# A change to a kernel

A Trainium2 kernel in raw Bass. Each change is traced through the code before it is run; then its result is given, and at the end why.

## The inputs

The reference program's inputs, by name, type and shape:

~~~text
x: float32 [2, 1024, 256]
ctx_1024: float32 [2, 77, 256]
L0_attn_ln_w: float32 [256]
L0_attn_ln_b: float32 [256]
L0_attn_in_proj_w: float32 [1160, 256]
L0_attn_conv_w: float32 [640, 1, 4]
L0_attn_conv_b: float32 [640]
L0_attn_dt_bias: float32 [8]
L0_attn_A_log: float32 [8]
L0_attn_D_skip: float32 [8]
L0_attn_norm_w: float32 [512]
L0_attn_out_proj_w: float32 [256, 512]
L0_ffn_gate_w: float32 [64, 256]
L0_ffn_gate_b: float32 [64]
L0_ffn_w1: float32 [64, 176, 256]
L0_ffn_w2: float32 [64, 256, 176]
L0_ffn_w3: float32 [64, 176, 256]
L0_ffn_ws1: float32 [352, 256]
L0_ffn_ws2: float32 [256, 352]
L0_ffn_ws3: float32 [352, 256]
~~~

## The kernel

This version passes the check below. Parts that the changes do not touch are left out, as marked.

~~~python
from contextlib import ExitStack
import numpy as np
import concourse.bass as bass
from concourse import mybir
F32 = mybir.dt.float32
I32 = mybir.dt.int32
U32 = mybir.dt.uint32
BF16 = mybir.dt.bfloat16
ALU = mybir.AluOpType
ACT = mybir.ActivationFunctionType
AX = mybir.AxisListType
P = 128
TOKENS, D = 2048, 256
SEQ = 1024
KD = D // P
TILES = 4
GROUP = TILES * P
GROUPS = TOKENS // GROUP
INNER, STATE, HEADS, HEAD = 512, 64, 8, 64
CONV_DIM, TAPS = INNER + 2 * STATE, 4
CB = CONV_DIM // P
PROJ = 2 * INNER + 2 * STATE + HEADS
CTX = 77
EXPERTS, TOP, CAP, FF = 64, 6, 128, 176
SHARED = 2 * FF
SB = [(0, 128), (128, 256), (256, SHARED)]
EPS = 1e-5
RING, BUF = 8, 4
PEEL = TOP + 1
TAIL = FF - P
W_UP = 2 * P + P // 2 + TAIL
# ... lines 32 to 35 left out
C_ID, C_LE, C_LT, C_ONE, C_IOTA, C_TOK, C_CARRY, C_PART, C_KEY = 0, 128, 256, 384, 512, 576, 592, 596, 600
# ... lines 37 to 57 left out
        self.sem, self.per, self.unit, self.ahead = ctx.enter_context(nc.semaphore(name)), per, unit, ahead
    def of(self, g, k=None):
        return (g * self.per + (self.per if k is None else k)) * self.unit
# ... lines 61 to 63 left out
def decoder_layer(nc, x, cst, picks, lnwb, w_in, conv_w, conv_b, rows8, skip_w, norm_w, w_out, ctx_in, ctx_t,
                  gate_t, gate_b, w_main, w_tail, ws1, ws3, ws2, out):
    ROW = D + EXPERTS + 1
    TOK = ROW - 1
    rows_dram = nc.dram_tensor("expert_rows", ((EXPERTS + 1) * CAP, ROW), F32, kind="Internal").ap()
    acc = nc.dram_tensor("second_sum", (TOKENS, D), F32, kind="Internal").ap()
# ... lines 70 to 72 left out
    TH = TILES * HEADS
    FILLS = 2 * TILES + CB + 2 * TILES + 1
    LIST = EXPERTS + RING
    with ExitStack() as ctx:
        def sb(name, shape, dt=F32):
# ... lines 78 to 83 stand in the diff
        ident, le, lt, ones = (cs[:, c:c + P] for c in (C_ID, C_LE, C_LT, C_ONE))
        iota = cs[:, C_IOTA:C_IOTA + EXPERTS]
        lt_b = sb("lt_b", [P, P], BF16)
        ones_b = sb("ones_b", [P, P], BF16)
        pick_s = sb("pick_s", [3 * TH, TH, P], BF16)
        lnwb_s = sb("lnwb_s", [P, 2, KD])
        w_in_s = sb("w_in_s", [P, KD, PROJ])
        conv_w_s = sb("conv_w_s", [P, CB, TAPS])
        conv_b_s = sb("conv_b_s", [P, CB])
# ... lines 93 to 99 stand in the diff
        gate_b_s = sb("gate_b_s", [P, EXPERTS])
        ws1_s = sb("ws1_s", [P, KD, SHARED])
        ws3_s = sb("ws3_s", [P, KD, SHARED])
        ws2_s = sb("ws2_s", [P, len(SB), D])
        minus_half = sb("minus_half", [P, TILES])
        blank = sb("blank", [P, ROW])
        x_s = sb("x_s", [P, TILES, D])
        y1 = sb("y1", [P, TILES, D])
        res = sb("res", [P, TILES, D])
        xh = sb("xh", [P, TILES, D])
        stats = sb("stats", [P, 4, TILES, 6])
        mv = sb("mv", [P, 4, TILES, 2])
# ... lines 112 to 118 stand in the diff
        dt_v, dt_abs, dt_u, dt_den, dt_s, dt_q, dt_p, dt_relu = (
# ... lines 120 to 148 stand in the diff
        exp_sum = sb("exp_sum", [P, 2, TILES])
        inv_sum = sb("inv_sum", [P, 2, TILES])
        probs = sb("probs", [P, TILES, CTX])
        probs_t = sb("probs_t", [CTX, TILES, P])
        x2 = sb("x2", [P, TILES, D])
        xf = sb("xf", [P, 2, TILES, ROW])
        xf_t = sb("xf_t", [P, KD, GROUP])
# ... lines 156 to 164 left out
        hs = sb("hs", [P, len(SB), GROUP])
        o_s = sb("o_s", [P, TILES, D])
        e_num = sb("e_num", [EXPERTS, 4])
        e_hot = sb("e_hot", [EXPERTS, EXPERTS])
        e_list = sb("e_list", [1, 2 * LIST + 1])
# ... lines 170 to 187 stand in the diff
        hx = over(xdt, BUF * 2 * P, [P, BUF, 2, P])
        yo = over(zs, 0, [P, BUF, D])
        def up_weights(q, k, n):
            lo = k * W_UP + n * P
            return w_ring[q][:, lo:lo + (P if n < 2 else W_UP - 2 * P)]
# ... lines 193 to 201 left out
        s_wout = signal("s_wout", INNER // P + 1)
# ... lines 203 to 209 left out
        s_res = signal("s_res", 1)
# ... lines 211 to 218 stand in the diff
        s_raw = signal("s_raw", CB)
        s_tap = signal("s_tap", CB * (TAPS - 1))
        s_conv = signal("s_conv", CB)
        c_moved = signal("c_moved", 1, 16)
# ... lines 223 to 225 left out
        s_poly = signal("s_poly", len(ATANH) + 1)
# ... lines 227 to 240 stand in the diff
        m_rows = signal("m_rows", 2 * TILES)
        s_drop = signal("s_drop", 2 * TILES)
        s_decay = signal("s_decay", 2 * TILES)
        s_m = signal("s_m", TILES)
        m_y = signal("m_y", TILES)
        m_off = signal("m_off", TILES)
# ... lines 247 to 259 stand in the diff
        t_var = signal("t_var", 3)
        t_rstd = signal("t_rstd", 3)
# ... lines 262 to 294 left out
        s_hs = signal("s_hs", len(SB))
        s_hm = signal("s_hm", len(SB))
        m_sh = signal("m_sh", TILES)
        s_o = signal("s_o", TILES)
# ... lines 299 to 315 left out
        flat = "p t h -> p (t h)"
        TURNS = EXPERTS // RING
        def heads(ap):
            return ap.unsqueeze(2).to_broadcast([ap.shape[0], HEADS, HEAD])
        def per_head(ap):
# ... lines 321 to 326 stand in the diff
            return C[t // 2][:, t % 2 * EXPERTS:(t % 2 + 1) * EXPERTS]
        def rank(t):
            return C[t // 2][:, D + t % 2 * EXPERTS:D + (t % 2 + 1) * EXPERTS]
# ... lines 330 to 334 left out
        class Step:
            def __init__(self, turn, j):
                self.turn, self.j = turn, j
            def of(self, sig, back=0):
                n = self.j + 1 - back
                return n * sig.per * sig.unit if self.turn is None else (self.turn * RING + n) * (sig.per * sig.unit)
# ... lines 341 to 351 left out
            def pair(self, sig, back):
# ... lines 353 to 476 left out
        def _(pool):
# ... lines 478 to 481 left out
            def inverse_root(slot, src, scale, g, var, done, k):
                pool.tensor_scalar(var_eps[:, slot, :], src, scale, EPS, ALU.mult, ALU.add).then_inc(var.sem, 1)
                pool.wait_ge(var.sem, var.of(g, k))
                pool.tensor_tensor(rstd[:, slot, :], var_eps[:, slot, :], minus_half[:], ALU.pow).then_inc(done.sem, 1)
# ... lines 486 to 513 left out
            def scan(g):
                def decayed_input(t):
                    if t == 0:
                        pool.wait_ge(s_ecum.sem, s_ecum.of(g))
                    pool.wait_ge(s_xdt.sem, s_xdt.of(g, t + 1))
                    if g and t == 0:
                        pool.wait_ge(m_state.sem, m_state.of(g - 1))
                    pool.tensor_tensor(per_head(xdec[:, t, :]), per_head(xdt[:, t, :]),
# ... lines 522 to 529 stand in the diff
                    pool.tensor_tensor(per_head(state[:, t + 1, :]), per_head(state[:, t, :]),
                                       heads(e_tot[0:STATE, t, :]), ALU.mult).then_inc(s_sdec.sem, 1)
# ... lines 532 to 539 left out
                gate(TILES - 1)
# ... lines 541 to 548 stand in the diff
                    residual(f)
# ... lines 550 to 553 left out
                inverse_root(4, mv[:, 3, :, 1], 1.0, g, t_var, t_rstd, 3)
# ... lines 555 to 560 left out
            def add_rows(step):
                rows, index, b = yo[:, step.buf(-1), :], tab_s[:, step.buf(-1), :], step.odd(-1)
# ... lines 563 to 584 left out
        def _(act):
            act.wait_ge(s_weights.sem, s_weights.of(0))
            act.activation(neg_a[:], rows8_s[:, 1, :], ACT.Exp).then_inc(s_exp_a.sem, 1)
            def channels(g):
                for t in range(TILES):
# ... lines 590 to 592 left out
                    for k in range(KD):
                        ins = act.activation(xnt[:, k, t * P:(t + 1) * P], DD[t % 2][:, k * P:(k + 1) * P],
# ... lines 595 to 603 stand in the diff
                act.wait_ge(m_x.sem, m_x.of(g, c + 1))
                if g and c == 0:
                    act.wait_ge(m_y.sem, m_y.of(g - 1))
                if g and c == 0:
                    act.wait_ge(c_moved.sem, c_moved.of(g - 1))
                act.activation(raw[:, c, TAPS - 1:], DD[c % 2][:], ACT.Copy)
                act.activation(conv[:, c, :], DD[c % 2][:], ACT.Identity,
                               scale=conv_w_s[:, c, TAPS - 1:TAPS], bias=conv_b_s[:, c:c + 1]).then_inc(s_raw.sem, 1)
# ... lines 612 to 626 stand in the diff
                act.activation(b_tok[:].rearrange("p t n -> p (t n)"), C[0][:, 0:TILES * STATE], ACT.Copy).then_inc(s_btok.sem, 1)
            def front(g):
# ... lines 629 to 633 left out
                conv_act(g, 1)
# ... lines 635 to 669 stand in the diff
                def softmax(t):
                    if t % 2 == 0:
                        act.wait_ge(s_max.sem, s_max.of(g, t // 2 * 2 + 2))
                    act.activation(probs[:, t, :], score(t), ACT.Exp,
                                   bias=neg_max[:, 0, t:t + 1], accum_out=exp_sum[:, 0, t:t + 1]).then_inc(s_probs.sem, 1)
                for t in range(TILES):
# ... lines 676 to 678 left out
                    act.activation(xl_t[:, t % 2].rearrange("p k c -> p (k c)"), B[t % 2][:, 0:D], ACT.Copy).then_inc(s_xlt.sem, 1)
# ... lines 680 to 693 left out
            def route_exp(g):
                for t in range(TILES):
                    if t % 2 == 0:
                        act.wait_ge(s_max.sem, s_max.of(g, TILES + t // 2 * 2 + 2))
                    act.activation(xf[:, g % 2, t, D:TOK], logit(t), ACT.Exp,
                                   bias=neg_max[:, 1, t:t + 1], accum_out=exp_sum[:, 1, t:t + 1]).then_inc(s_elg.sem, 1)
            def shared_act(g, n):
                lo, hi = SB[n]
# ... lines 702 to 705 left out
            def tail_and_front(g, f):
# ... lines 707 to 721 left out
                if f is not None:
                    conv_act(f, 2)
                shared_act(g, 0)
                if f is not None:
# ... lines 726 to 731 stand in the diff
                    token_major(f)
            rounds(front, scan, tail_and_front)
            act.wait_ge(s_elist.sem, s_elist.of(0))
            n_active = number_of(act, slice(2 * LIST, 2 * LIST + 1), EXPERTS, 1)
# ... lines 736 to 754 left out
        def _(dve):
# ... lines 756 to 815 left out
            def dt_after(g):
# ... lines 817 to 831 left out
                dve.scalar_tensor_tensor(out=dt_p[:], in0=dt_p[:], scalar=1.0, in1=dt_s[:],
                                         op0=ALU.add, op1=ALU.mult).then_inc(s_poly.sem, 1)
                dve.wait_ge(s_poly.sem, s_poly.of(g))
                dve.wait_ge(s_dtv.sem, s_dtv.of(g))
                dve.scalar_tensor_tensor(out=dt[:].rearrange(flat), in0=dt_p[:], scalar=2.0,
                                         in1=dt_relu[:], op0=ALU.mult, op1=ALU.add).then_inc(s_dt.sem, 1)
                dve.wait_ge(s_dt.sem, s_dt.of(g, 1))
                if g == 0:
                    dve.wait_ge(s_wout.sem, s_wout.of(0))
# ... lines 841 to 851 stand in the diff
                first_norm(g)
# ... lines 853 to 857 left out
                dve.tensor_scalar(neg_a[:], neg_a[:], -1.0, None, ALU.mult).then_inc(s_wout.sem, 1)
# ... lines 859 to 866 stand in the diff
                conv_taps(g, 1)
                dt_before(g)
                conv_taps(g, 2)
# ... lines 870 to 875 stand in the diff
                if g:
# ... lines 877 to 895 stand in the diff
                if g * GROUP % SEQ == 0:
                    dve.memset(state[:, 0, :], 0.0).then_inc(s_state.sem, 1)
                else:
                    dve.tensor_copy(state[:, 0, :], state[:, TILES, :]).then_inc(s_state.sem, 1)
                dve.wait_ge(m_g.sem, m_g.of(g))
# ... lines 901 to 935 stand in the diff
                for t in range(TILES):
                    if t % 2 == 0:
                        dve.wait_ge(m_out.sem, m_out.of(g, t // 2 * 2 + 2))
                    if g and t == 0:
                        dve.wait_ge(s_xl.sem, s_xl.of(g - 1))
                    dve.scalar_tensor_tensor(out=x1[:, t, :], in0=half_bank(A, t),
                                             scalar=rstd[:, 2, t:t + 1], in1=res[:, t, :],
                                             op0=ALU.mult, op1=ALU.add).then_inc(s_x1.sem, 1)
# ... lines 944 to 998 left out
            def shared_mult(g, n):
                lo, hi = SB[n]
# ... lines 1001 to 1004 left out
            def place(g):
# ... lines 1006 to 1018 left out
                for t in range(TILES):
                    dve.wait_ge(s_order.sem, s_order.of(g, t + 1))
                    dve.tensor_scalar(slot_i[:, g % 2, t, :], top_key[:, t, :], -1.0, float(KEY), ALU.mult, ALU.add).then_inc(s_slot.sem, 1)
            def layer_out(g, tiles):
                for t in tiles:
# ... lines 1024 to 1026 left out
                        dve.wait_ge(o_out.sem, o_out.of(g - 1))
                    dve.tensor_tensor(o_s[:, t, :], half_bank(C, t % 2), x2[:, t, :], ALU.add).then_inc(s_o.sem, 1)
# ... lines 1029 to 1034 stand in the diff
                norm_stats(2, x1, g, s_x1, t_stats, t_mv, 0)
                if g:
                    dve.wait_ge(t_xl.sem, t_xl.of(g - 1))
                normed(xl, x1, 2, 3, g, t_rstd, 2, s_xl)
                if f is not None:
                    conv_taps(f, 2)
                attention_max(g)
                if f is not None:
# ... lines 1043 to 1056 left out
                if f is not None:
# ... lines 1058 to 1060 left out
                if f is not None:
                    conv_taps(f, 4)
# ... lines 1063 to 1068 stand in the diff
                    shared_mult(g, 1)
                    shared_mult(g, 2)
# ... lines 1071 to 1074 left out
            dve.tensor_scalar(active, A[0][0:EXPERTS, 0:1], 1.0, None, ALU.min).then_inc(s_elist.sem, 1)
            dve.wait_ge(m_cnt.sem, m_cnt.of(0, 2))
            dve.tensor_copy(e_rank, A[1][0:EXPERTS, 0:1]).then_inc(s_elist.sem, 1)
# ... lines 1078 to 1125 left out
        def _(pe):
            def blocks(src, dst, n):
                for k in range(n):
                    ins = pe.transpose(dst[:, k * P:(k + 1) * P], src[:, k * P:(k + 1) * P], ident)
                return ins
            def turn_in(g):
                if g == 0:
                    pe.wait_ge(s_const.sem, s_const.of(0))
                for t in range(TILES):
                    pe.wait_ge(s_xh.sem, s_xh.of(g, t + 1))
                    if g and t == 0:
                        pe.wait_ge(s_drop.sem, s_drop.of(g - 1))
# ... lines 1138 to 1155 stand in the diff
                if c == 0:
# ... lines 1157 to 1159 left out
                for k in range(KD):
                    ins = pe.matmul(DD[c % 2][:], w_in_s[:, k, INNER + c * P:INNER + (c + 1) * P],
                                    xnt[:, k, :], start=(k == 0), stop=(k == KD - 1))
                ins.then_inc(m_x.sem, 1)
            def project_dt(g):
                pe.wait_ge(s_raw.sem, s_raw.of(g, CB - 1))
                for t in range(TILES):
                    for k in range(KD):
                        ins = pe.matmul(DD[1][:, t * HEADS:(t + 1) * HEADS], xnt[:, k, t * P:(t + 1) * P],
                                        w_in_s[:, k, PROJ - HEADS:], start=(k == 0), stop=(k == KD - 1))
                ins.then_inc(m_dt.sem, 1)
            def token_major(g):
                pe.wait_ge(s_z.sem, s_z.of(g))
                for t in range(TILES):
# ... lines 1174 to 1180 stand in the diff
                pe.wait_ge(s_conv.sem, s_conv.of(g))
                if g:
                    pe.wait_ge(s_fits.sem, s_fits.of(g - 1))
                for t in range(TILES):
                    ins = pe.transpose(C[0][:, t * STATE:(t + 1) * STATE], conv[0:STATE, CB - 1, t * P:(t + 1) * P],
                                       ident[0:STATE, 0:STATE])
                ins.then_inc(t_b.sem, 1)
# ... lines 1188 to 1195 left out
            def scan_in(g):
# ... lines 1197 to 1199 left out
                pe.matmul(C[1][:, TH:2 * TH], ones, a_all, start=True, stop=True).then_inc(m_cum.sem, 1)
                pe.matmul(C[1][0:TH, 2 * TH:2 * TH + P], a_all, le, start=True, stop=True).then_inc(m_cum.sem, 1)
                pe.wait_ge(c_moved.sem, c_moved.of(g))
                pe.wait_ge(s_btok.sem, s_btok.of(g))
                for t in range(TILES):
                    ins = pe.matmul(C[0][:, t * P:(t + 1) * P], conv[0:STATE, CB - 1, t * P:(t + 1) * P],
                                    c_t[:, t * P:(t + 1) * P], start=True, stop=True)
                ins.then_inc(m_g.sem, 1)
            def scan(g):
                def rows(t):
# ... lines 1210 to 1216 stand in the diff
                            h = t * HEADS + half * (HEADS // 2) + j
                            ins = pe.matmul(DD[half][:, j * P:(j + 1) * P], pick_s[:, h, :], cum_parts[:],
                                            start=True, stop=True)
# ... lines 1220 to 1282 stand in the diff
                    pe.wait_ge(s_xl.sem, s_xl.of(g, t + 1))
                    blocks(xl[:, t, :], B[t % 2], KD).then_inc(t_xl.sem, 1)
                turn_xl(0)
                for t in range(TILES):
# ... lines 1287 to 1295 left out
                    for k in range(KD):
                        ins = pe.matmul(score(t), xl_t[:, t % 2, k, :], ctx_t_s[:, k, :],
# ... lines 1298 to 1318 left out
            def logits(g):
                for t in range(TILES):
                    if t >= 2:
                        pe.wait_ge(s_xft.sem, s_xft.of(g, t + 1))
                    for k in range(KD):
                        ins = pe.matmul(logit(t), xf_t[:, k, t * P:(t + 1) * P], gate_s[:, k, :],
# ... lines 1325 to 1355 left out
            def shared_out(g, tiles):
                if g:
                    pe.wait_ge(s_hm.sem, s_hm.of(g))
                if g:
                    pe.wait_ge(s_fits.sem, s_fits.of(g))
                pe.wait_ge(s_gm.sem, s_gm.of(min(g + 1, GROUPS - 1)))
                if tiles[0]:
                    pe.wait_ge(s_o.sem, s_o.of(g, tiles[0]))
                for t in tiles:
                    for n, (lo, hi) in enumerate(SB):
                        ins = pe.matmul(half_bank(C, t % 2), hs[0:hi - lo, n, t * P:(t + 1) * P],
                                        ws2_s[0:hi - lo, n, :], start=(n == 0), stop=(n == len(SB) - 1))
                    ins.then_inc(m_sh.sem, 1)
# ... lines 1369 to 1491 left out
~~~

## The check

Each version is built for the chip and then run in the instruction-level simulator with its race detector on. The run must end, and the outputs must be finite and agree with the reference within bounds. A version can fail by a data race, a semaphore race, a deadlock, NaN or inf, wrong values, a read of memory that it has not written, or a refusal by the build. The simulator fills memory that was never written with NaN and refuses most reads of bytes that still belong to an earlier tile.

## Change 1, to the kernel above

~~~diff
--- before.py
+++ after.py
@@ -78,6 +78,13 @@
             return ctx.enter_context(nc.sbuf_tensor(name, shape, dt))
         def signal(name, per, unit=1, ahead=0):
             return Signal(nc, ctx, name, per, unit, ahead)
+        def over(tensor, start, shape):
+            axes = " ".join("abc"[:len(tensor.shape) - 1])
+            flat = tensor[:].rearrange(f"p {axes} -> p ({axes})")
+            size = int(np.prod(shape[1:]))
+            names = " ".join("abcd"[:len(shape) - 1])
+            return flat[0:shape[0], start:start + size].rearrange(f"p ({names}) -> p {names}",
+                                                                  **dict(zip("abcd", shape[1:])))
         bank = [ctx.enter_context(nc.psum_tensor(f"bank{i}", [P, 512], F32)) for i in range(8)]
         A, B, C, DD = bank[0:2], bank[2:4], bank[4:6], bank[6:8]
         cs = sb("cs", [P, C_ALL])
@@ -93,7 +100,6 @@
         rows8_s = sb("rows8_s", [P, 2, HEADS])
         neg_a = sb("neg_a", [P, HEADS])
         skip_w_s = sb("skip_w_s", [P, INNER // P])
-        skip_diag = sb("skip_diag", [P, INNER // P, P])
         norm_w_s = sb("norm_w_s", [P, INNER // P])
         w_out_s = sb("w_out_s", [P, INNER // P, D])
         gate_s = sb("gate_s", [P, KD, EXPERTS])
@@ -112,7 +118,7 @@
         var_eps = sb("var_eps", [P, 5, TILES])
         rstd = sb("rstd", [P, 5, TILES])
         xnt = sb("xnt", [P, KD, GROUP])
-        zs = sb("zs", [P, TILES, INNER])
+        zs = sb("zs", [P, INNER // P, GROUP])
         raw = sb("raw", [P, CB, GROUP + TAPS - 1])
         conv = sb("conv", [P, CB, GROUP])
         c_t = sb("c_t", [STATE, GROUP])
@@ -120,29 +126,27 @@
             sb(f"dt_{n}", [P, TH]) for n in ("v", "abs", "u", "den", "s", "q", "p", "relu"))
         dt = sb("dt", [P, TILES, HEADS])
         a_s = sb("a_s", [P, TILES, HEADS])
-        xs = sb("xs", [P, TILES, INNER])
+        skipped = sb("skipped", [P, INNER // P, GROUP])
         b_tok = sb("b_tok", [P, TILES, STATE])
         xdt = sb("xdt", [P, TILES, INNER])
-        cum = sb("cum", [P, TILES, HEADS])
+        minus_cum = sb("minus_cum", [P, TILES, HEADS])
         to_end = sb("to_end", [P, TILES, HEADS])
-        e_cum = sb("e_cum", [P, TILES, HEADS])
-        e_end = sb("e_end", [P, TILES, HEADS])
+        e_end = to_end
         e_tot = sb("e_tot", [P, TILES, HEADS])
         cum_parts = sb("cum_parts", [3 * TH, P], BF16)
         cum_mid = sb("cum_mid", [TH, P], BF16)
-        cum_rest = sb("cum_rest", [TH, 2, P])
+        cum_rest = sb("cum_rest", [TH, P])
         xdec = sb("xdec", [P, TILES, INNER])
         gm = sb("gm", [P, TILES, P])
         m_s = sb("m_s", [P, TILES, HEADS, P])
         state = sb("state", [STATE, TILES + 1, INNER])
-        y_off = sb("y_off", [P, TILES, INNER])
-        yg = y_off
-        square = sb("square", [P, INNER], BF16)
-        sumsq = sb("sumsq", [P, TILES])
-        yg_t = sb("yg_t", [P, 2, INNER // P, P])
+        c_dec = sb("c_dec", [STATE, 2, HEADS, P])
+        y_t = sb("y_t", [P, INNER // P, GROUP])
         x1 = sb("x1", [P, TILES, D])
         xl = sb("xl", [P, TILES, D])
         xl_t = sb("xl_t", [P, 2, KD, P])
+        square = over(xl, 0, [P, 2, INNER // P, P])
+        sq_sum = over(xl_t, 0, [P, TILES, P])
         ctx_s = sb("ctx_s", [CTX, D])
         ctx_t_s = sb("ctx_t_s", [P, KD, CTX])
         neg_max = sb("neg_max", [P, 2, TILES])
@@ -170,18 +174,11 @@
         e_list_i = sb("e_list_i", [1, 2 * LIST + 1], I32)
         weight = sb("weight", [P, BUF])
         tab_s = sb("tab_s", [P, BUF, 1], I32)
-        def over(tensor, start, shape):
-            axes = " ".join("abc"[:len(tensor.shape) - 1])
-            flat = tensor[:].rearrange(f"p {axes} -> p ({axes})")
-            size = int(np.prod(shape[1:]))
-            names = " ".join("abcd"[:len(shape) - 1])
-            return flat[0:shape[0], start:start + size].rearrange(f"p ({names}) -> p {names}",
-                                                                  **dict(zip("abcd", shape[1:])))
         w_a = over(m_s, 0, [P, 4, W_ROW])
         w_b, w_c = over(raw, 0, [P, 2, W_ROW]), over(conv, 0, [P, 2, W_ROW])
         w_ring = [w_a[:, 0], w_a[:, 1], w_a[:, 2], w_a[:, 3], w_b[:, 0], w_b[:, 1], w_c[:, 0], w_c[:, 1]]
-        w_last = over(xs, 0, [TAIL, RING, D])
-        rows_a, rows_b = over(y_off, 0, [P, 6, ROW]), over(xdec, 0, [P, 2, ROW])
+        w_last = over(skipped, 0, [TAIL, RING, D])
+        rows_a, rows_b = over(y_t, 0, [P, 6, ROW]), over(xdec, 0, [P, 2, ROW])
         xb = [rows_a[:, q] for q in range(6)] + [rows_b[:, 0], rows_b[:, 1]]
         xb_t = over(xdec, 2 * ROW, [P, BUF, KD, P])
         h1 = over(xdt, 0, [P, BUF, 2, P])
@@ -211,8 +208,8 @@
         s_xh = signal("s_xh", TILES)
         t_xh = signal("t_xh", TILES)
         s_xnt = signal("s_xnt", TILES)
-        m_z = signal("m_z", TILES)
-        s_z = signal("s_z", TILES)
+        m_z = signal("m_z", INNER // P)
+        s_z = signal("s_z", INNER // P)
         m_dt = signal("m_dt", 1)
         m_x = signal("m_x", CB)
         s_halo = signal("s_halo", 1)
@@ -227,14 +224,13 @@
         s_dt = signal("s_dt", 2)
         t_x = signal("t_x", TILES)
         t_b = signal("t_b", 1)
-        s_xs = signal("s_xs", TILES)
+        s_skip = signal("s_skip", INNER // P)
         s_btok = signal("s_btok", 1)
         s_xdt = signal("s_xdt", TILES)
         m_cum = signal("m_cum", 3)
         s_cum = signal("s_cum", 2)
         s_parts = signal("s_parts", 6)
-        s_ecum = signal("s_ecum", 3)
-        s_diag = signal("s_diag", INNER // P)
+        s_ecum = signal("s_ecum", 2)
         s_xdec = signal("s_xdec", TILES)
         m_g = signal("m_g", 1)
         s_gm = signal("s_gm", 1)
@@ -247,13 +243,13 @@
         m_state = signal("m_state", TILES)
         s_sdec = signal("s_sdec", TILES)
         s_state = signal("s_state", TILES + 1)
-        s_yoff = signal("s_yoff", TILES)
+        s_cdec = signal("s_cdec", TILES)
         s_ysum = signal("s_ysum", TILES)
         s_yg = signal("s_yg", TILES)
         ctx_loaded = signal("ctx_loaded", 2, 16)
-        s_sumsq = signal("s_sumsq", TILES)
-        t_yg = signal("t_yg", TILES)
-        s_ygt = signal("s_ygt", TILES)
+        s_square = signal("s_square", TILES)
+        s_sqsum = signal("s_sqsum", TILES)
+        m_sumsq = signal("m_sumsq", 1)
         m_out = signal("m_out", TILES)
         t_stats = signal("t_stats", 2 * TILES)
         t_mv = signal("t_mv", 2 * TILES)
@@ -321,6 +317,11 @@
             return ap.rearrange("p (h c) -> p h c", h=HEADS)
         def half_bank(banks, t):
             return banks[t // 2][:, t % 2 * D:(t % 2 + 1) * D]
+        def of_tile(rows, t):
+            return rows[:, :, t * P:(t + 1) * P]
+        def by_chunk(ap):
+            return ap.rearrange("p (c l) -> p c l", l=P)
+        sumsq = C[0][:, 508:512]
         def score(t):
             return C[t // 2][:, t % 2 * P:t % 2 * P + CTX]
         def logit(t):
@@ -522,8 +523,8 @@
                                        heads(e_end[:, t, :]), ALU.mult).then_inc(s_xdec.sem, 1)
                 def gate(t):
                     pool.wait_ge(s_ysum.sem, s_ysum.of(g, t + 1))
-                    pool.wait_ge(s_z.sem, s_z.of(g, t + 1))
-                    pool.tensor_tensor(yg[:, t, :], yg[:, t, :], zs[:, t, :], ALU.mult).then_inc(s_yg.sem, 1)
+                    pool.wait_ge(s_z.sem, s_z.of(g))
+                    pool.tensor_tensor(of_tile(y_t, t), of_tile(y_t, t), of_tile(zs, t), ALU.mult).then_inc(s_yg.sem, 1)
                 decayed_input(0)
                 for t in range(TILES):
                     pool.wait_ge(s_state.sem, s_state.of(g, t + 1))
@@ -541,8 +542,8 @@
             def tail_and_front(g, f):
                 done = 0 if f is not None else 2 * (TILES - 1)
                 scatter(g - 1, range(done, done + TOP))
-                pool.wait_ge(s_sumsq.sem, s_sumsq.of(g))
-                inverse_root(2, sumsq[:], 1.0 / INNER, g, t_var, t_rstd, 1)
+                pool.wait_ge(t_var.sem, t_var.of(g, 1))
+                pool.tensor_tensor(rstd[:, 2, :], var_eps[:, 2, :], minus_half[:], ALU.pow).then_inc(t_rstd.sem, 1)
                 pool.wait_ge(t_mv.sem, t_mv.of(g, TILES))
                 inverse_root(3, mv[:, 2, :, 1], 1.0, g, t_var, t_rstd, 2)
                 if f is not None:
@@ -595,9 +596,9 @@
                                              ACT.Identity, scale=lnwb_s[:, 0, k:k + 1], bias=lnwb_s[:, 1, k:k + 1])
                     ins.then_inc(s_xnt.sem, 1)
             def gate_z(g):
-                for t in range(TILES):
-                    act.wait_ge(m_z.sem, m_z.of(g, t + 1))
-                    act.activation(zs[:, t, :], DD[t % 2][:], ACT.Silu).then_inc(s_z.sem, 1)
+                for c in range(INNER // P):
+                    act.wait_ge(m_z.sem, m_z.of(g, c + 1))
+                    act.activation(zs[:, c, :], DD[c % 2][:], ACT.Silu).then_inc(s_z.sem, 1)
             def raw_x(g, c):
                 if c == 0:
                     act.wait_ge(s_halo.sem, s_halo.of(g))
@@ -612,15 +613,17 @@
             def conv_act(g, c):
                 act.wait_ge(s_tap.sem, s_tap.of(g, (TAPS - 1) * (c + 1)))
                 act.activation(conv[:, c, :], conv[:, c, :], ACT.Silu).then_inc(s_conv.sem, 1)
+            def skip(g):
+                for c in range(INNER // P):
+                    act.wait_ge(s_conv.sem, s_conv.of(g, c + 1))
+                    if g and c == 0:
+                        act.wait_ge(s_ysum.sem, s_ysum.of(g - 1))
+                    act.activation(skipped[:, c, :], conv[:, c, :], ACT.Identity,
+                                   scale=skip_w_s[:, c:c + 1]).then_inc(s_skip.sem, 1)
             def small_exp(g):
                 act.wait_ge(s_dtv.sem, s_dtv.of(g, 2))
                 act.activation(dt_u[:], dt_abs[:], ACT.Exp, scale=-1.0).then_inc(s_u.sem, 1)
             def token_major(g):
-                for t in range(TILES):
-                    act.wait_ge(t_x.sem, t_x.of(g, t + 1))
-                    if g and t == 0:
-                        act.wait_ge(s_xdt.sem, s_xdt.of(g - 1))
-                    act.activation(xs[:, t, :], DD[t % 2][:], ACT.Copy).then_inc(s_xs.sem, 1)
                 act.wait_ge(t_b.sem, t_b.of(g))
                 if g:
                     act.wait_ge(m_state.sem, m_state.of(g - 1))
@@ -635,35 +638,34 @@
                 gate_z(g)
                 for c in range(2, CB):
                     conv_act(g, c)
+                skip(g)
                 token_major(g)
             def scan(g):
                 act.wait_ge(s_cum.sem, s_cum.of(g))
                 act.wait_ge(m_cum.sem, m_cum.of(g))
-                act.activation(e_cum[:].rearrange(flat), cum[:].rearrange(flat), ACT.Exp).then_inc(s_ecum.sem, 1)
                 act.activation(e_end[:].rearrange(flat), to_end[:].rearrange(flat), ACT.Exp).then_inc(s_ecum.sem, 1)
                 act.activation(e_tot[:].rearrange(flat), C[1][:, TH:2 * TH], ACT.Exp).then_inc(s_ecum.sem, 1)
                 for t in range(TILES):
+                    if t >= 2:
+                        act.wait_ge(m_off.sem, m_off.of(g, t - 1))
+                    elif g and t == 0:
+                        act.wait_ge(m_off.sem, m_off.of(g - 1))
                     for half in range(2):
                         act.wait_ge(m_rows.sem, m_rows.of(g, 2 * t + half + 1))
+                        some = slice(half * (HEADS // 2), (half + 1) * (HEADS // 2))
+                        act.activation(c_dec[:, t % 2, some, :], DD[half][0:STATE, :].rearrange("p (h l) -> p h l", l=P),
+                                       ACT.Exp).then_inc(s_decay.sem, 1)
                         for j in range(HEADS // 2):
                             h = half * (HEADS // 2) + j
-                            ins = act.activation(m_s[:, t, h, :], DD[half][:, j * P:(j + 1) * P], ACT.Relu,
-                                                 scale=-1.0, bias=cum[:, t, h:h + 1])
+                            ins = act.activation(m_s[:, t, h, :], DD[half][:, j * P:(j + 1) * P], ACT.Exp,
+                                                 bias=minus_cum[:, t, h:h + 1])
                         ins.then_inc(s_drop.sem, 1)
-                    for half in range(2):
-                        act.wait_ge(s_drop.sem, s_drop.of(g, 2 * t + half + 1))
-                        pair = m_s[:, t, half * (HEADS // 2):(half + 1) * (HEADS // 2), :]
-                        act.activation(pair, pair, ACT.Exp, scale=-1.0).then_inc(s_decay.sem, 1)
             def out_side(g, f):
                 for t in range(TILES):
-                    act.wait_ge(t_yg.sem, t_yg.of(g, t + 1))
+                    act.wait_ge(s_yg.sem, s_yg.of(g, t + 1))
                     if t >= 2:
-                        act.wait_ge(m_out.sem, m_out.of(g, t - 1))
-                    act.activation(yg_t[:, t % 2].rearrange("p k c -> p (k c)"), B[t % 2][:], ACT.Copy).then_inc(s_ygt.sem, 1)
-                    act.wait_ge(s_yg.sem, s_yg.of(g, t + 1))
-                    if g or t:
-                        act.wait_ge(s_sumsq.sem, s_sumsq.of(g, t))
-                    act.activation(square[:], yg[:, t, :], ACT.Square, accum_out=sumsq[:, t:t + 1]).then_inc(s_sumsq.sem, 1)
+                        act.wait_ge(s_sqsum.sem, s_sqsum.of(g, t - 1))
+                    act.activation(square[:, t % 2], of_tile(y_t, t), ACT.Square).then_inc(s_square.sem, 1)
                     if f is not None and t < 2:
                         raw_x(f, t)
             def attention(g):
@@ -726,6 +728,7 @@
                     conv_act(f, 3)
                 shared_act(g, 1)
                 if f is not None:
+                    skip(f)
                     conv_act(f, 4)
                 shared_act(g, 2)
                 if f is not None:
@@ -841,11 +844,13 @@
                 dve.tensor_tensor(a_s[:], dt[:], neg_a[:].unsqueeze(1).to_broadcast([P, TILES, HEADS]),
                                   ALU.mult).then_inc(s_dt.sem, 1)
             def inputs(g):
-                for t in range(TILES):
-                    dve.wait_ge(s_xs.sem, s_xs.of(g, t + 1))
+                dve.wait_ge(s_dt.sem, s_dt.of(g, 1))
+                for t in range(TILES):
+                    dve.wait_ge(t_x.sem, t_x.of(g, t + 1))
                     if g and t == 0:
                         dve.wait_ge(s_xdec.sem, s_xdec.of(g - 1))
-                    dve.tensor_tensor(per_head(xdt[:, t, :]), per_head(xs[:, t, :]), heads(dt[:, t, :]),
+                        dve.wait_ge(m_y.sem, m_y.of(g - 1))
+                    dve.tensor_tensor(per_head(xdt[:, t, :]), per_head(DD[t % 2][:]), heads(dt[:, t, :]),
                                       ALU.mult).then_inc(s_xdt.sem, 1)
             def front(g):
                 halo(g)
@@ -859,8 +864,6 @@
                 for k in range(INNER // P):
                     dve.tensor_scalar(w_out_s[:, k, :], w_out_s[:, k, :], norm_w_s[:, k:k + 1], None,
                                       ALU.mult).then_inc(s_wout.sem, 1)
-                for c in range(INNER // P):
-                    dve.tensor_scalar(skip_diag[:, c, :], ident, skip_w_s[:, c:c + 1], None, ALU.mult).then_inc(s_diag.sem, 1)
                 dve.tensor_copy(lt_b[:], lt).then_inc(s_small.sem, 1)
                 dve.tensor_copy(ones_b[:], ones).then_inc(s_small.sem, 1)
                 conv_taps(g, 0)
@@ -870,6 +873,7 @@
                 conv_taps(g, 3)
                 conv_taps(g, 4)
                 dt_after(g)
+                inputs(g)
                 scan_in(g)
             def scan_in(g):
                 dve.wait_ge(m_cum.sem, m_cum.of(g))
@@ -877,19 +881,21 @@
                     dve.wait_ge(m_rows.sem, m_rows.of(g - 1))
                 rows = C[1][0:TH, 2 * TH:2 * TH + P]
                 dve.tensor_copy(cum_parts[0:TH, :], rows).then_inc(s_parts.sem, 1)
-                dve.tensor_copy(cum[:].rearrange(flat), C[1][:, 0:TH]).then_inc(s_cum.sem, 1)
+                dve.tensor_scalar(minus_cum[:].rearrange(flat), C[1][:, 0:TH], -1.0, None, ALU.mult).then_inc(s_cum.sem, 1)
                 dve.wait_ge(s_parts.sem, s_parts.of(g, 1))
-                dve.tensor_tensor(cum_rest[:, 0, :], rows, cum_parts[0:TH, :], ALU.subtract).then_inc(s_parts.sem, 1)
+                dve.tensor_tensor(cum_rest[:], rows, cum_parts[0:TH, :], ALU.subtract).then_inc(s_parts.sem, 1)
                 dve.wait_ge(s_cum.sem, s_cum.of(g, 1))
-                dve.tensor_tensor(to_end[:].rearrange(flat), C[1][:, TH:2 * TH], cum[:].rearrange(flat),
-                                  ALU.subtract).then_inc(s_cum.sem, 1)
+                if g:
+                    dve.wait_ge(s_xdec.sem, s_xdec.of(g - 1))
+                dve.tensor_tensor(to_end[:].rearrange(flat), C[1][:, TH:2 * TH], minus_cum[:].rearrange(flat),
+                                  ALU.add).then_inc(s_cum.sem, 1)
                 dve.wait_ge(s_parts.sem, s_parts.of(g, 2))
-                dve.tensor_copy(cum_mid[:], cum_rest[:, 0, :]).then_inc(s_parts.sem, 1)
+                dve.tensor_copy(cum_mid[:], cum_rest[:]).then_inc(s_parts.sem, 1)
                 dve.wait_ge(s_parts.sem, s_parts.of(g, 3))
-                dve.tensor_tensor(cum_rest[:, 1, :], cum_rest[:, 0, :], cum_mid[:], ALU.subtract).then_inc(s_parts.sem, 1)
+                dve.tensor_tensor(cum_rest[:], cum_rest[:], cum_mid[:], ALU.subtract).then_inc(s_parts.sem, 1)
                 dve.tensor_copy(cum_parts[TH:2 * TH, :], cum_mid[:]).then_inc(s_parts.sem, 1)
                 dve.wait_ge(s_parts.sem, s_parts.of(g, 4))
-                dve.tensor_copy(cum_parts[2 * TH:3 * TH, :], cum_rest[:, 1, :]).then_inc(s_parts.sem, 1)
+                dve.tensor_copy(cum_parts[2 * TH:3 * TH, :], cum_rest[:]).then_inc(s_parts.sem, 1)
             def scan(g):
                 if g:
                     dve.wait_ge(s_state.sem, s_state.of(g - 1))
@@ -901,35 +907,42 @@
                 dve.tensor_tensor(gm[:], C[0][:].rearrange("p (t l) -> p t l", t=TILES),
                                   le.unsqueeze(1).to_broadcast([P, TILES, P]), ALU.mult).then_inc(s_gm.sem, 1)
                 dve.wait_ge(s_gm.sem, s_gm.of(g))
-                inputs(g)
-                def add_inter(t):
+                dve.wait_ge(c_moved.sem, c_moved.of(g))
+                def add_skip(t):
                     dve.wait_ge(m_y.sem, m_y.of(g, t + 1))
-                    dve.wait_ge(s_yoff.sem, s_yoff.of(g, t + 1))
-                    dve.tensor_tensor(yg[:, t, :], B[t % 2][:], y_off[:, t, :], ALU.add).then_inc(s_ysum.sem, 1)
+                    if t == 0:
+                        dve.wait_ge(s_skip.sem, s_skip.of(g))
+                    if g and t == 0:
+                        dve.wait_ge(m_out.sem, m_out.of(g - 1))
+                        dve.wait_ge(s_square.sem, s_square.of(g - 1))
+                    dve.tensor_tensor(of_tile(y_t, t), by_chunk(B[t % 2][:]), of_tile(skipped, t), ALU.add).then_inc(s_ysum.sem, 1)
                 for t in range(TILES):
                     dve.wait_ge(s_decay.sem, s_decay.of(g, 2 * t + 2))
-                    dve.tensor_tensor(m_s[:, t], m_s[:, t],
-                                      gm[:, t, :].unsqueeze(1).to_broadcast([P, HEADS, P]), ALU.mult).then_inc(s_m.sem, 1)
+                    dve.tensor_tensor(c_dec[:, t % 2], c_dec[:, t % 2],
+                                      c_t[:, t * P:(t + 1) * P].unsqueeze(1).to_broadcast([STATE, HEADS, P]),
+                                      ALU.mult).then_inc(s_cdec.sem, 1)
+                    dve.wait_ge(s_drop.sem, s_drop.of(g, 2 * t + 2))
+                    dve.scalar_tensor_tensor(out=m_s[:, t], in0=m_s[:, t], scalar=1.0,
+                                             in1=gm[:, t, :].unsqueeze(1).to_broadcast([P, HEADS, P]),
+                                             op0=ALU.min, op1=ALU.mult).then_inc(s_m.sem, 1)
                     dve.wait_ge(m_state.sem, m_state.of(g, t + 1))
                     dve.wait_ge(s_sdec.sem, s_sdec.of(g, t + 1))
                     dve.tensor_tensor(state[:, t + 1, :], C[1][0:STATE, :], state[:, t + 1, :], ALU.add).then_inc(s_state.sem, 1)
-                    dve.wait_ge(m_off.sem, m_off.of(g, t + 1))
-                    if t == 0:
-                        dve.wait_ge(s_ecum.sem, s_ecum.of(g))
-                    if g and t == 0:
-                        dve.wait_ge(t_yg.sem, t_yg.of(g - 1))
-                    if g and t == 0:
-                        dve.wait_ge(s_sumsq.sem, s_sumsq.of(g - 1))
-                    dve.tensor_tensor(per_head(y_off[:, t, :]), per_head(A[t % 2][:]),
-                                      heads(e_cum[:, t, :]), ALU.mult).then_inc(s_yoff.sem, 1)
                     if t:
-                        add_inter(t - 1)
+                        add_skip(t - 1)
                     if t % 2 and g:
                         layer_out(g - 1, (t - 1, t))
                     if g == 0 and t < 3:
                         (first_norm, first_apply, second_apply)[t](1)
-                add_inter(TILES - 1)
+                add_skip(TILES - 1)
+            def sum_squares(g):
+                for t in range(TILES):
+                    dve.wait_ge(s_square.sem, s_square.of(g, t + 1))
+                    dve.tensor_reduce(sq_sum[:, t, :], square[:, t % 2].rearrange("p c l -> p l c"), AX.X,
+                                      ALU.add).then_inc(s_sqsum.sem, 1)
             def block_out(g):
+                dve.wait_ge(m_sumsq.sem, m_sumsq.of(g))
+                dve.tensor_scalar(var_eps[:, 2, :], sumsq, 1.0 / INNER, EPS, ALU.mult, ALU.add).then_inc(t_var.sem, 1)
                 dve.wait_ge(t_rstd.sem, t_rstd.of(g, 1))
                 if g:
                     dve.wait_ge(s_res.sem, s_res.of(g))
@@ -1029,6 +1042,8 @@
             def tail_and_front(g, f):
                 if f is not None:
                     halo(f)
+                sum_squares(g)
+                if f is not None:
                     conv_taps(f, 0)
                     conv_taps(f, 1)
                 block_out(g)
@@ -1063,6 +1078,7 @@
                     shared_mult(g, 1)
                     place(g)
                     shared_mult(g, 2)
+                    inputs(f)
                     scan_in(f)
                 else:
                     place(g)
@@ -1138,18 +1154,18 @@
                     if t >= 2:
                         pe.wait_ge(s_xnt.sem, s_xnt.of(g, t - 1))
                     blocks(xh[:, t, :], DD[t % 2], KD).then_inc(t_xh.sem, 1)
-            def project_z(g, tiles=range(TILES)):
+            def project_z(g):
                 if g == 0:
                     pe.wait_ge(s_weights.sem, s_weights.of(0))
-                for t in tiles:
-                    if t == 0:
+                for c in range(INNER // P):
+                    if c == 0:
                         pe.wait_ge(s_raw.sem, s_raw.of(g))
-                    if t == 1:
+                    if c == 1:
                         pe.wait_ge(s_dtv.sem, s_dtv.of(g, 1))
-                    if t >= 2:
-                        pe.wait_ge(s_z.sem, s_z.of(g, t - 1))
+                    if c >= 2:
+                        pe.wait_ge(s_z.sem, s_z.of(g, c - 1))
                     for k in range(KD):
-                        ins = pe.matmul(DD[t % 2][:], xnt[:, k, t * P:(t + 1) * P], w_in_s[:, k, 0:INNER],
+                        ins = pe.matmul(DD[c % 2][:], w_in_s[:, k, c * P:(c + 1) * P], xnt[:, k, :],
                                         start=(k == 0), stop=(k == KD - 1))
                     ins.then_inc(m_z.sem, 1)
             def project_x(g, c):
@@ -1174,7 +1190,7 @@
                     if t == 0:
                         pe.wait_ge(s_conv.sem, s_conv.of(g, CB - 1))
                     if t >= 2:
-                        pe.wait_ge(s_xs.sem, s_xs.of(g, t - 1))
+                        pe.wait_ge(s_xdt.sem, s_xdt.of(g, t - 1))
                     for c in range(INNER // P):
                         ins = pe.transpose(DD[t % 2][:, c * P:(c + 1) * P], conv[:, c, t * P:(t + 1) * P], ident)
                     ins.then_inc(t_x.sem, 1)
@@ -1210,7 +1226,7 @@
                     for half in range(2):
                         if t == 0:
                             if t == 0 and half == 0:
-                                pe.wait_ge(s_xs.sem, s_xs.of(g))
+                                pe.wait_ge(s_xdt.sem, s_xdt.of(g))
                         else:
                             pe.wait_ge(s_drop.sem, s_drop.of(g, 2 * t - 1 + half))
                         for j in range(HEADS // 2):
@@ -1220,63 +1236,59 @@
                         ins.then_inc(m_rows.sem, 1)
                 pe.wait_ge(s_parts.sem, s_parts.of(g))
                 rows(0)
-                for t in range(TILES):
-                    pe.wait_ge(s_state.sem, s_state.of(g, t + 1))
-                    if g and t == 0:
-                        pe.wait_ge(s_hs.sem, s_hs.of(g - 1))
-                    if t >= 2:
-                        pe.wait_ge(s_yoff.sem, s_yoff.of(g, t - 1))
-                    pe.matmul(A[t % 2][:], c_t[:, t * P:(t + 1) * P], state[:, t, :], start=True, stop=True).then_inc(m_off.sem, 1)
-                    if t == 0:
-                        rows(1)
+                def head(t, h):
+                    lo, c = h % 2 * HEAD, h // 2
+                    return B[t % 2][lo:lo + HEAD, c * P:(c + 1) * P]
+                for t in range(TILES):
                     pe.wait_ge(s_xdec.sem, s_xdec.of(g, t + 1))
                     if t == 0:
                         pe.wait_ge(s_ecum.sem, s_ecum.of(g))
+                        pe.wait_ge(s_cum.sem, s_cum.of(g))
+                    else:
+                        pe.wait_ge(s_state.sem, s_state.of(g, t + 1))
+                    pe.matmul(C[1][0:STATE, :], b_tok[:, t, :], xdec[:, t, :], start=True, stop=True).then_inc(m_state.sem, 1)
+                    if t + 1 < TILES:
+                        rows(t + 1)
+                    if t % 2 and g:
+                        shared_out(g - 1, (t - 1, t))
                     if t == 0:
-                        pe.wait_ge(s_cum.sem, s_cum.of(g))
-                    pe.matmul(C[1][0:STATE, :], b_tok[:, t, :], xdec[:, t, :], start=True, stop=True).then_inc(m_state.sem, 1)
-                    if g and t == 0:
-                        pe.wait_ge(s_hm.sem, s_hm.of(g - 1))
-                    if g == 0 and t == 0:
-                        pe.wait_ge(s_diag.sem, s_diag.of(0))
+                        pe.wait_ge(s_state.sem, s_state.of(g, 1))
+                        if g:
+                            pe.wait_ge(s_hm.sem, s_hm.of(g - 1))
                     if t >= 2:
                         pe.wait_ge(s_ysum.sem, s_ysum.of(g, t - 1))
-                    for c in range(INNER // P):
-                        pe.matmul(B[t % 2][:, c * P:(c + 1) * P], conv[:, c, t * P:(t + 1) * P],
-                                  skip_diag[:, c, :], start=(c == 0), stop=False)
-                    if t + 2 < TILES:
-                        rows(t + 2)
-                    if t % 2 and g:
-                        shared_out(g - 1, (t - 1, t))
+                    pe.wait_ge(s_cdec.sem, s_cdec.of(g, t + 1))
+                    for h in range(HEADS):
+                        ins = pe.matmul(head(t, h), state[:, t, h * HEAD:(h + 1) * HEAD], c_dec[:, t % 2, h, :],
+                                        start=(h < 2), stop=False, skip_group_check=True)
+                    ins.then_inc(m_off.sem, 1)
                     pe.wait_ge(s_m.sem, s_m.of(g, t + 1))
                     pe.wait_ge(s_xdt.sem, s_xdt.of(g, t + 1))
                     for h in range(HEADS):
-                        ins = pe.matmul(B[t % 2][:, h * HEAD:(h + 1) * HEAD], m_s[:, t, h, :],
-                                        xdt[:, t, h * HEAD:(h + 1) * HEAD], start=False, stop=(h == HEADS - 1))
+                        ins = pe.matmul(head(t, h), xdt[:, t, h * HEAD:(h + 1) * HEAD], m_s[:, t, h, :],
+                                        start=False, stop=True, skip_group_check=True)
                     ins.then_inc(m_y.sem, 1)
                     if t == TILES - 2 and g + 1 < GROUPS:
                         turn_in(g + 1)
             def block_out(g, f):
                 if g == 0:
                     pe.wait_ge(s_wout.sem, s_wout.of(0))
-                def turn_yg(t):
-                    pe.wait_ge(s_yg.sem, s_yg.of(g, t + 1))
-                    if t < 2:
-                        pe.wait_ge(s_ysum.sem, s_ysum.of(g, min(t + 3, TILES)))
-                    blocks(yg[:, t, :], B[t % 2], INNER // P).then_inc(t_yg.sem, 1)
-                turn_yg(0)
                 for t in range(TILES):
                     if f is not None and t < 2:
                         project_x(f, t)
-                    if t + 1 < TILES:
-                        turn_yg(t + 1)
-                    pe.wait_ge(s_ygt.sem, s_ygt.of(g, t + 1))
-                    if t == 0:
-                        pe.wait_ge(s_yoff.sem, s_yoff.of(g))
+                    pe.wait_ge(s_yg.sem, s_yg.of(g, t + 1))
+                    if g and t == 0:
+                        pe.wait_ge(s_hs.sem, s_hs.of(g - 1))
                     for k in range(INNER // P):
-                        ins = pe.matmul(half_bank(A, t), yg_t[:, t % 2, k, :], w_out_s[:, k, :],
+                        ins = pe.matmul(half_bank(A, t), y_t[:, k, t * P:(t + 1) * P], w_out_s[:, k, :],
                                         start=(k == 0), stop=(k == INNER // P - 1))
                     ins.then_inc(m_out.sem, 1)
+                if g:
+                    pe.wait_ge(s_o.sem, s_o.of(g - 1))
+                for t in range(TILES):
+                    pe.wait_ge(s_sqsum.sem, s_sqsum.of(g, t + 1))
+                    ins = pe.matmul(sumsq[:, t:t + 1], sq_sum[:, t, :], ones[:, 0:1], start=True, stop=True)
+                ins.then_inc(m_sumsq.sem, 1)
             def scores(g):
                 pe.wait_ge(ctx_loaded.sem, ctx_loaded.of(g))
                 def turn_xl(t):
~~~

### Trace

**Step 1. The diff, in order.**
- `over` moves up. `skip_diag`, `xs`, `cum`, `e_cum`, `y_off`, `yg_t`, `sumsq` and the bf16 `square` go.
- `zs`, `skipped` and `y_t` are [P, 4, 512], channel-major. `minus_cum` and `c_dec` [64, 2, 8, 128] are new, `e_end` aliases `to_end`, and `cum_rest` has one slot.
- `square` lies on `xl`, `sq_sum` on `xl_t`, `sumsq` on C[0] columns 508:512. `w_last` moves to `skipped`, `rows_a` to `y_t`.
- Signals: `s_ecum` is 2; `s_skip`, `s_cdec`, `s_square`, `s_sqsum`, `m_sumsq` are new.
- Pool: `gate` per token tile of the channel-major `y_t` and `zs`, and `pow` waits on `t_var`.
- ACT: `gate_z` per chunk, `skip`, direct Exp into `c_dec` and `m_s`, Square into two slots.
- DVE: `inputs` reads DD and moves before `scan_in`; `add_skip`, the `c_dec` product, min/mult and `sum_squares` are new.
- PE: transposed z, state matmul first, `head(t, h)` outputs, `y_t` used directly, `sumsq` matmuls.

**Step 2. Shapes and overlays.** `xl` has 4·256 = 1024 floats and `square` needs 2·4·128 = 1024. `xl_t` has 512 and `sq_sum` 512. `w_last` needs 8·256 = 2048 and `skipped` has 2048. `rows_a` needs 6·321 = 1926 of 2048. `over` names two or three axes correctly for each. SBUF grows by 8192 for `c_dec` and loses 2048+4096+1024+512+128+128+16 = 7952, net 240 bytes. The total cannot be formed.

**Step 3. Does the transposed algebra hold?** z: `w_in_s[:, k, c*P:(c+1)*P]` as stationary and `xnt[:, k, :]` as moving give [channel, 512 tokens], one bank. `head` puts h at chunk h//2, partitions 0 or 64, so channel h·64+d. The inter term contracts `state[n, d]` with `c_dec[n, l]` over 64 partitions; the intra term contracts `xdt[s, d]` with `m_s[s, l]` over 128. `skipped` scales per channel. `w_out_s[:, k, :]` matches chunk k. All indices agree.

**Step 4. PSUM bits in B.** `start=(h < 2)`: h=0 clears the bank on partitions 0-63, h=1 on 64-127. The Trainium skill's PSUM page makes the zero region bank × written quadrants, so h=1 leaves h=0's bits alone. Heads 2 to 7 find clear bits and overwrite. The second loop with `start=False` adds to all eight. The groups use disjoint columns or disjoint quadrants, so nothing is lost.

**Step 5. Is the decay right without Relu?** DD holds cum_l on every partition. Exp with bias `minus_cum` gives exp(cum_l − cum_s), at most 1 where l ≥ s. Where l < s it can be large, even inf. `op0=ALU.min` with 1.0 precedes the multiply by `gm`, which `le` has zeroed there, so inf becomes 1 and then 0. No inf·0 occurs. An intermediate inf remains possible, depending on input magnitudes that are not printed. `to_end` = total + `minus_cum`, correct.

**Step 6. `c_dec` slots.** ACT t=0, 1 write slots 0, 1. t=2 waits `m_off.of(g, 1)`, t=3 waits 2, and the next group waits all four. PE increments `m_off` after reading that slot, and had waited `s_cdec`. DVE waits `s_decay.of(g, 2*t+2)` for both halves. `c_t` is a DMA target: `c_moved.of(g)` now guards DVE. Could the next DMA overwrite `c_t` during DVE's read? Its wait is left out, but `c_t` was formerly read by the `m_off` matmul, and `m_off` now follows `s_cdec`, so a wait for the last old reader covers the new one.

**Step 7. PE/ACT/DVE/Pool cycle, group g.** PE: rows(0), state 0, rows(1) (`s_drop` 1, 2), off 0, y 0. ACT t=1 needs `m_rows` 3, 4: issued. DVE t=0 needs decay 2, drop 2, `m_state` 1: issued. PE t=1 needs `s_state` 2, from DVE t=0, then rows(2), then shared_out(0,1), off 1. DVE t=1 does `add_skip(0)` on `m_y` 1, then `layer_out` on the issued `m_sh`. PE t=2 waits `s_ysum` 1: supplied. At t=2, `turn_in(g+1)` waits all 8 drops; rows(3) is issued and ACT t=3 needs only `m_off` 2. PE t=3 shared_out waits `s_o` 2, from DVE t=1. No cycle.

**Step 8. C[1].** State 0 no longer waits `s_state` 1, but waits `s_ecum` (now 2) and `s_cum`, while rows(0) waited all `s_parts`. Those are all readers of cum in C[1]. t ≥ 1 waits the DVE add. The read of `state[:, 0]` is covered by the moved `s_state.of(g, 1)`.

**Step 9. `inputs` earlier.** PE t_x t=2 waits `s_xdt` 1. In the tail, DVE reaches `inputs(f)` after `place(g)` and `shared_mult(g, 2)`. Could PE's transposes precede work those need? ACT's old `xs` copy also came after `shared_act(g, 2)`, and PE `token_major(f)` waits `s_fits.of(f-1)` in the same function, so shared and rank matmuls must already be ahead. PE's tail order itself is left out. `xdt` overwrites wait `s_xdec` and `m_y` of g−1. rows(0) waits all `s_xdt` before reusing DD.

**Step 10. In-place pieces.** `to_end` is rewritten only after `s_xdec.of(g-1)`. `minus_cum`'s ACT readers finished before DVE passed `s_drop` of g−1. `cum_rest` is overwritten after `s_parts` 3 (the cum_mid copy) and copied out after 4. Counts: 6 increments, as declared.

**Step 11. `y_t`, `skipped`, `zs`.** `add_skip` waits `m_out.of(g-1)` and `s_square.of(g-1)`, both readers. `skip` waits `s_ysum.of(g-1)`. Does `skip_w_s` arrive before ACT reads it? The w_out scaling and old skip scaling followed DVE's load waits, ahead of `conv_taps(0, 0)`, and ACT's `s_conv` depends on `s_tap`, so the order is transitive. In the tail `skip(f)` follows conv_act 3, and four `s_conv` suffice. ACT has passed all `s_yg` in `out_side` before later chunks.

**Step 12. Sum of squares.** ACT t=2 waits `s_sqsum` 1; DVE `sum_squares` needs only squares and `halo`. ACT's raw_x(f, 0) needs halo, placed before. `xl`'s old PE reads precede the `t_xl` ACT waited on. New `xl` writes follow `m_sumsq` and `t_rstd`. `xl_t` writes follow `t_xl`. C[0]: PE waits `s_o.of(g-1)` before writing 508:512; later scores wait `s_xl`, after DVE read `sumsq`.

**Step 13. Mixed increments of `t_var`.** DVE makes 3g+1; Pool waits for it before its own 3g+2 and 3g+3. DVE's next one follows the consumption of the third rstd. Ordered, so no wait can be met by the wrong increment.

**Step 14. Other banks and the expert phase.** B at t=0 waits `s_hm.of(g-1)`; A waits `s_hs.of(g-1)` in `block_out`. Attention writes B only after `s_xl`, past all `s_ysum`. Expert weights are chosen by `s_elist`, produced by DVE after the last `add_skip`, though the loads are left out. Operands: each DVE instruction has one PSUM tensor at most, Pool none. The call sites of `project_z` are left out; only its definition is printed.

**Step 15. Weighing.** No fault stands. The riskiest new access is `sumsq` in C[0], closed by `pe.wait_ge(s_o.sem, s_o.of(g - 1))` and DVE's `m_sumsq` wait. What remains is possible inf in masked `m_s` entries, removed by the min, and the unseen SBUF total. The forecast is a pass.

Verdict before the run: it passes the check (chance of passing: 77 in 100).

### Result

The version produced NaN or inf.

~~~text
NonfiniteError: dt.float32@bank7_set+256:[[512, 128], [1, 128]]_acted has 43 nonfinite elements, 0.262451171875%
~~~

## Trying a fix

Step 5 named this inf. The message's bank7 is `DD[1]`; offset 256, width 128 is `j` = 2, head 6; 43 of 16384 exponentials overflow, before `ALU.min`. The exponent must be capped first: `Relu` then `Exp` does so on ACT, needing positive `cum`.

~~~diff
--- before.py
+++ after.py
@@ -130,5 +130,5 @@
         b_tok = sb("b_tok", [P, TILES, STATE])
         xdt = sb("xdt", [P, TILES, INNER])
-        minus_cum = sb("minus_cum", [P, TILES, HEADS])
+        cum = sb("cum", [P, TILES, HEADS])
         to_end = sb("to_end", [P, TILES, HEADS])
         e_end = to_end
@@ -655,10 +655,14 @@
                         some = slice(half * (HEADS // 2), (half + 1) * (HEADS // 2))
                         act.activation(c_dec[:, t % 2, some, :], DD[half][0:STATE, :].rearrange("p (h l) -> p h l", l=P),
-                                       ACT.Exp).then_inc(s_decay.sem, 1)
+                                       ACT.Exp)
                         for j in range(HEADS // 2):
                             h = half * (HEADS // 2) + j
-                            ins = act.activation(m_s[:, t, h, :], DD[half][:, j * P:(j + 1) * P], ACT.Exp,
-                                                 bias=minus_cum[:, t, h:h + 1])
+                            ins = act.activation(m_s[:, t, h, :], DD[half][:, j * P:(j + 1) * P], ACT.Relu,
+                                                 scale=-1.0, bias=cum[:, t, h:h + 1])
                         ins.then_inc(s_drop.sem, 1)
+                    for half in range(2):
+                        act.wait_ge(s_drop.sem, s_drop.of(g, 2 * t + half + 1))
+                        pair = m_s[:, t, half * (HEADS // 2):(half + 1) * (HEADS // 2), :]
+                        act.activation(pair, pair, ACT.Exp, scale=-1.0).then_inc(s_decay.sem, 1)
             def out_side(g, f):
                 for t in range(TILES):
@@ -882,5 +886,5 @@
                 rows = C[1][0:TH, 2 * TH:2 * TH + P]
                 dve.tensor_copy(cum_parts[0:TH, :], rows).then_inc(s_parts.sem, 1)
-                dve.tensor_scalar(minus_cum[:].rearrange(flat), C[1][:, 0:TH], -1.0, None, ALU.mult).then_inc(s_cum.sem, 1)
+                dve.tensor_copy(cum[:].rearrange(flat), C[1][:, 0:TH]).then_inc(s_cum.sem, 1)
                 dve.wait_ge(s_parts.sem, s_parts.of(g, 1))
                 dve.tensor_tensor(cum_rest[:], rows, cum_parts[0:TH, :], ALU.subtract).then_inc(s_parts.sem, 1)
@@ -888,6 +892,6 @@
                 if g:
                     dve.wait_ge(s_xdec.sem, s_xdec.of(g - 1))
-                dve.tensor_tensor(to_end[:].rearrange(flat), C[1][:, TH:2 * TH], minus_cum[:].rearrange(flat),
-                                  ALU.add).then_inc(s_cum.sem, 1)
+                dve.tensor_tensor(to_end[:].rearrange(flat), C[1][:, TH:2 * TH], cum[:].rearrange(flat),
+                                  ALU.subtract).then_inc(s_cum.sem, 1)
                 dve.wait_ge(s_parts.sem, s_parts.of(g, 2))
                 dve.tensor_copy(cum_mid[:], cum_rest[:]).then_inc(s_parts.sem, 1)
~~~

`Relu` makes the drop nonnegative, so the second `Exp` lies between 0 and 1. `s_decay` still counts two per tile and now follows both `c_dec` writes and both in-place exponentials in the ACT queue; `s_drop` still releases the banks. No wait forms a cycle, and no tensor grows. The risk is a fault hidden behind the early stop, in the overlays or `sumsq`, or a detector that does not accept `s_decay` for the `c_dec` writes. Chance of passing: 83 in 100.

The patched version passed the check.

The run confirms that capping the exponent before `Exp` removes the inf, and the check found no second fault in the patched version; it was not run on a chip. The patch cures the fault but gives up the single pass into `m_s`: the `c_dec` product now also waits for both in-place exponentials. `ALU.min` and the later `s_drop` wait remain, both now redundant. "needing positive `cum`" is inexact: `cum` is unnegated, and its values are not positive.

## Why change 1 failed

Deciding here is that an intermediate inf fails. The rule comes from the check, which names NaN or inf among the failures, and from the message, which reports an activation's own result; `op0=ALU.min` and the zeros of `gm` act in a later instruction. Before the change, `ACT.Relu` with `scale=-1.0, bias=cum[:, t, h:h + 1]` protected these lines.

On a chip, likely only the checker objects: by the code, min(inf, 1) is 1, and 1 times a masked 0 is 0. The ScalarE page does not give Exp's result for a finite overflowing input, and a chip was not run.

The trace in hindsight. Step 5 reached the place. Its statements that the value can be "large, even inf" and that "No inf·0 occurs" hold by the code. It followed the data to the product and assumed that a value clipped one instruction later counts as harmless. It wrote that an intermediate inf "remains possible" and left it. The false sentence is in step 15, "No fault stands": that the inf is "removed by the min" does not help, because the activation's own result already fails the check.

The failure list names "NaN or inf" apart from wrong values and does not limit it to the outputs. The removed lines also showed the danger, since they clamped the drop before `Exp`. Deleting a clamp that stands in front of an exponential, with up to 127 decay steps between l and s, called for a bound on the exponent. An average decay of about 0.7 per step over that span suffices to overflow. The space count in step 2 recounts correctly to 240 bytes.

To carry over. When a change moves a clamp from before an exponential to after it, bound the exponent on the masked entries as well, because this check rejects an inf in the activation's own result even if the next instruction discards it.
